# A change to a kernel

A Trainium2 kernel in raw Bass. Each change is traced through the code before it is run; then its result is given, and at the end why.

## The inputs

The reference program's inputs, by name, type and shape:

~~~text
x: float32 [2, 64, 1024]
ctx_4096: float32 [2, 1024, 1024]
L0_xattn_x1_scale: float32 [1]
L0_xattn_x1_zp: float32 [1]
L0_xattn_x2_scale: float32 [1]
L0_xattn_x2_zp: float32 [1]
L0_attn_Wq: float32 [1024, 1024]
L0_attn_Wk: float32 [256, 1024]
L0_attn_Wv: float32 [256, 1024]
L0_attn_Wo: float32 [1024, 1024]
L0_ffn_qweight: int8 [1024, 1024]
L0_ffn_scales: float32 [1024]
L0_ffn_bias: float32 [1024]
L0_ffn_lora_A: float32 [16, 1024]
L0_ffn_lora_B: float32 [1024, 16]
~~~

## The kernel

This version passes the check below. Parts that the changes do not touch are left out, as marked.

~~~python
import struct
from contextlib import ExitStack
import concourse.bass as bass
from concourse import mybir
P = 128
B, T, E = 2, 64, 1024
KT = E // P
HALF = 512
HKV, DH = 8, 32
A, R = 2, 4
G = 4
LORA_R = 16
LORA_SCALE = 2.0
EPS = 1e-5
HIGH_BYTE = 0x64
HALF_BASE = 1024.0
HALF_FILL = struct.unpack("<f", bytes([0, HIGH_BYTE, 0, HIGH_BYTE]))[0]
FILLS = [(0, 4), (4, 4), (8, 4), (12, 4)]
UNITS = B * KT
WARM_0, WARM_1 = 2, 6
F32 = mybir.dt.float32
F32R = mybir.dt.float32r
BF16 = mybir.dt.bfloat16
F16 = mybir.dt.float16
U8 = mybir.dt.uint8
I8 = mybir.dt.int8
ALU = mybir.AluOpType
ACT = mybir.ActivationFunctionType
AX = mybir.AxisListType
PIECES = [(0, 2), (2, 2), (4, 4)]
OUT_PIECES = [(0, HALF), (HALF, HALF // 2), (HALF + HALF // 2, HALF // 2)]
WO_PIECES = [(0, 2 * P), (2 * P, 4 * P), (6 * P, 2 * P)]
WO_PAD = 16
def unit(b, k):
    return k * B + b
C_ID, C_COS, C_SIN, C_MASK = 0, P, P + DH, P + 2 * DH
C_ALL = P + 2 * DH + T
S1, S2, Z1, Z2 = range(4)
def build(nc, x, ctx_in, params, consts, wkvT, wqT, woT, qwT, aT, bT, bias, scales, out):
    with ExitStack() as es:
        def sb(name, shape, dt):
            return es.enter_context(nc.sbuf_tensor(name, shape, dt))
        def sem(name):
            return es.enter_context(nc.semaphore(name))
        def at(name, address, shape, dt):
            return nc.alloc_sbuf_tensor_at(name, shape, dt, offset=address)
        banks = es.enter_context(nc.psum_tensor("bank", [P, 8 * HALF], F32))
        bank = [banks[:, i * HALF:(i + 1) * HALF] for i in range(8)]
# ... lines 49 to 52 left out
        ctxq = sb("ctxq", [P, UNITS * E], F16)
# ... lines 54 to 59 left out
        sc = sb("sc", [P, 9], F32)
        z_u8 = sb("z_u8", [P, 1], U8)
        xs = sb("xs", [P, E], F32)
        x0r = sb("x0r", [P, E], F32)
        x1 = sb("x1", [P, E], F32)
        x1c = sb("x1c", [P, E], F32)
        nrm = sb("nrm", [P, E], F32)
        nT = sb("nT", [P, KT, P], F32)
        y_u8 = sb("y_u8", [P, E], U8)
        q1 = sb("q1", [P, E], BF16)
        q1T = sb("q1T", [P, KT, P], BF16)
        onesb = sb("onesb", [P, T], BF16)
        identb = sb("identb", [P, P], BF16)
        maskb = sb("maskb", [P, G, T], BF16)
        stats = sb("stats", [P, 2, 6], F32)
        mv = sb("mv", [P, 2], F32)
        psum = sb("psum", [P, 3, 3], F32)
        mean = sb("mean", [P, 3], F32)
        sqsum = sb("sqsum", [P, 3], F32)
        rs = sb("rs", [P, 3, 5], F32)
        rot_tab = sb("rot_tab", [P, 2 * DH], F32)
# ... lines 81 to 97 left out
        qw_words = late[:, 0:2 * E].bitcast(mybir.dt.int32).rearrange("p (k n) -> p k n", k=KT)
        qw8 = late[:, 0:2 * E].bitcast(I8).rearrange("p (k n) -> p k n", k=KT)
        qwf = at("qwf", wq_at, [P, KT, E], F32R)
# ... lines 101 to 111 left out
        rot = att[:, 7168:8192]
        qT = turned[:, 0:E].rearrange("p (k t) -> p k t", k=KT)
        cT = turned[:, E:2 * E].rearrange("p (k t) -> p k t", k=KT)
        base = turned[:, 2 * E:3 * E]
        outs = att[:, 0:E]
        sq_out = rot
        ident = cst[:, C_ID:C_ID + P]
        cos, sin = rot_tab[:, 0:DH], rot_tab[:, DH:2 * DH]
        XT = [None, [bank[0], bank[6], bank[1]], [bank[2], bank[3], bank[4]]]
        XP, XS = [bank[2], bank[3]], [bank[4], bank[5]]
        QP, KP, VP = bank[7], bank[5], bank[6]
        KTP, QTP = bank[0], [bank[1], bank[7]]
        SCO = [bank[2], bank[3], bank[4], bank[5]]
        score_pairs = [banks[:, (2 + 2 * j) * HALF:(4 + 2 * j) * HALF].rearrange("p (r n) -> p r n", r=2)
                       for j in range(2)]
        PTP = [bank[2], bank[4]]
        CTP, RIP = [[bank[0], bank[1]], [bank[3], bank[5]]], [bank[6], bank[7]]
        WOP = [bank[0], bank[1], bank[6]]
        FFP = [bank[5], bank[7], bank[1]]
        LDP = bank[0]
        LUP = [bank[6], bank[2]]
        s_par, s_cst, s_x = sem("par_loaded"), sem("ident_loaded"), sem("x_loaded")
        s_tabs = sem("rotary_and_mask_loaded")
        s_ctx = [sem(f"ctx{c}_loaded") for c in range(KT + 1)]
        s_wq = [sem(f"wq{c}_loaded") for c in range(4)]
        s_wkv = [sem(f"wkv{c}_loaded") for c in range(2)]
        s_wo = [sem(f"wo{c}_loaded") for c in range(4)]
        s_qw, s_scl, s_bia = sem("qw_loaded"), sem("scales_loaded"), sem("bias_loaded")
        s_aT, s_bT = sem("aT_loaded"), sem("bT_loaded")
        s_out = sem("out_stored")
        s_warm = sem("warm_ready")
        s_sc = sem("scalars_step")
        s_cb = sem("bf16_ident_ready")
        s_mb = sem("bf16_mask_ready")
        s_ones = sem("ones_ready")
        s_bn = sem("bn_stats_done")
        s_mv = sem("mean_var_ready")
        s_var = sem("variance_ready")
        s_sd = sem("deviation_ready")
        s_nw = sem("newton_step")
        s_n0 = sem("x_normed")
        s_y = sem("q1_rounded")
        s_q1 = sem("q1_ready")
        s_row = sem("rowconst_ready")
        s_x0r = sem("x0r_ready")
        s_q1t = sem("q1_transposed")
        s_q1T = sem("q1T_ready")
        s_u8 = sem("ctx_rounded")
        s_fill = [sem(f"high_bytes{c}_filled") for c in range(len(FILLS))]
        s_xs = sem("column_sums_done")
        s_xp = sem("cross_product_done")
        s_x1a = sem("x1_partial")
        s_x1 = sem("x1_ready")
        s_mean = sem("mean_ready")
        s_psum = sem("first_sums_added")
        s_cen = sem("centred")
        s_cena = sem("last_piece_centred")
        s_nt = sem("norm_transposed")
        s_nTa = sem("nT_first_half_ready")
        s_nTb = sem("nT_second_half_ready")
        s_sq = sem("squares_summed")
        s_tab = sem("rotation_tables_ready")
        s_q = sem("q_done")
# ... lines 175 to 187 left out
        s_pt = sem("exp_transposed")
        s_pT = sem("pT_ready")
# ... lines 190 to 195 left out
        s_cT = sem("cT_ready")
# ... lines 197 to 201 left out
        s_qwf = sem("qwf_ready")
# ... lines 203 to 206 left out
        block = es.enter_context(nc.Block())
        def halves():
            return [(h, slice(h * HALF, (h + 1) * HALF)) for h in range(2)]
        def fill(engine, c):
            u0, n = FILLS[c]
            words = ctxq[:, u0 * E:(u0 + n) * E].bitcast(F32)
            engine.memset(words, HALF_FILL).then_inc(s_fill[c], 1)
        @block.sync
        def _(sp):
            sp.dma_start(xs[:, :], x).then_inc(s_x, 16)
            ctx_v = ctx_in.rearrange("b (k p) n -> p k b n", p=P)
            raw_v = raw[:, :].rearrange("p (k b n) -> p k b n", k=KT, b=B)
            for k in range(KT - 1):
                sp.dma_start(raw_v[:, k], ctx_v[:, k]).then_inc(s_ctx[k], 16)
            for h, cols in halves():
                sp.dma_start(raw_v[:, KT - 1, :, cols], ctx_v[:, KT - 1, :, cols]).then_inc(s_ctx[KT - 1 + h], 16)
            sp.dma_start(cst[:, P:C_ALL], consts[:, P:C_ALL]).then_inc(s_tabs, 16)
            wkv_v = wkvT.rearrange("(k p) n -> p k n", p=P)
            for c in range(2):
                sp.dma_start(wkv[:, 4 * c:4 * c + 4, :], wkv_v[:, 4 * c:4 * c + 4, :]).then_inc(s_wkv[c], 16)
            wq_v = wqT.rearrange("(k p) n -> p k n", p=P)
            for c in range(4):
                h, kk = divmod(c, 2)
                ks, ns = slice(4 * kk, 4 * kk + 4), slice(h * HALF, (h + 1) * HALF)
                sp.dma_start(wq[:, ks, ns], wq_v[:, ks, ns]).then_inc(s_wq[c], 16)
            sp.dma_start(aTs[:, :, :], aT.rearrange("p (k n) -> p k n", k=KT)).then_inc(s_aT, 16)
            wo_v = woT.rearrange("(k p) n -> p k n", p=P)
            sp.wait_ge(s_u8, UNITS + 2)
            sp.dma_start(qw_words, qwT.rearrange("(k p) n -> p k n", p=P)).then_inc(s_qw, 16)
            for c in range(4):
                sp.dma_start(wo[:, 2 * c:2 * c + 2, :], wo_v[:, 2 * c:2 * c + 2, :]).then_inc(s_wo[c], 16)
            sp.dma_start(bia, bias.partition_broadcast(P)).then_inc(s_bia, 16)
            for j in range(P // LORA_R):
                sp.dma_start(bTs[j * LORA_R:(j + 1) * LORA_R, :], bT).then_inc(s_bT, 16)
            sp.dma_start(scl, scales.partition_broadcast(P)).then_inc(s_scl, 16)
            for j, (at0, n) in enumerate(OUT_PIECES):
                sp.wait_ge(s_fin, j + 1)
                sp.dma_start(out[:, at0:at0 + n], outs[:, at0:at0 + n]).then_inc(s_out, 16)
            sp.wait_ge(s_out, 16 * len(OUT_PIECES))
        @block.scalar
        def _(act):
            act.dma_start(par[:, :], params).then_inc(s_par, 16)
            act.dma_start(ident, consts[:, C_ID:C_ID + P]).then_inc(s_cst, 16)
            def deviation(i):
                act.wait_ge(s_var, i + 1)
                nc.scalar.activation(rs[:, i, 1:2], rs[:, i, 0:1], ACT.Sqrt).then_inc(s_sd, 1)
            def squares(i):
                if i == 1:
                    act.wait_ge(s_cen, 2)
                    act.wait_ge(s_cena, 1)
                else:
                    act.wait_ge(s_x2, len(WO_PIECES))
                nc.scalar.activation(sq_out, nrm[:, :], ACT.Square, accum_out=sqsum[:, i:i + 1]).then_inc(s_sq, 1)
            def centre_last(i, src):
                act.wait_ge(s_mean, i)
                nc.scalar.activation(nrm[:, HALF:E], src[:, HALF:E], ACT.Identity,
                                     bias=mean[:, i:i + 1]).then_inc(s_cena, 1)
            act.wait_ge(s_warm, 1)
            nc.scalar.activation(warm[:, :], warm[:, :], ACT.Sqrt).then_inc(s_warm, 1)
            deviation(0)
            act.wait_ge(s_y, 1)
            nc.scalar.activation(q1[:, :], y_u8[:, :], ACT.Identity, bias=sc[:, 3:4],
                                 accum_out=rowsum[:, 0:1]).then_inc(s_q1, 1)
            act.wait_ge(s_q1t, 1)
            nc.scalar.activation(q1T[:, :, :], XT[1][0][:, :].bitcast(BF16), ACT.Copy).then_inc(s_q1T, 1)
            act.wait_ge(s_tabs, 16)
            nc.scalar.activation(maskb[:, :, :], cst[:, C_MASK:C_MASK + T].unsqueeze(1).to_broadcast([P, G, T]),
                                 ACT.Copy).then_inc(s_mb, 1)
            centre_last(1, x1)
            for j, (k, n) in enumerate(PIECES[0:2]):
                act.wait_ge(s_nt, j + 1)
                nc.scalar.activation(nT[:, k:k + n, :], XT[1][j][:, 0:n * P], ACT.Copy).then_inc(s_nTa, 1)
            squares(1)
            deviation(1)
            nc.scalar.activation(warm[:, :], warm[:, :], ACT.Exp).then_inc(s_warm, 1)
            act.wait_ge(s_kt, 1)
            nc.scalar.activation(kT[:, :, :], KTP[:, 0:2 * P], ACT.Copy).then_inc(s_kT, 1)
            def take_queries(a):
                act.wait_ge(s_qt, a + 1)
                nc.scalar.activation(qT[:, 4 * a:4 * a + 4, :], QTP[a][:, :], ACT.Copy).then_inc(s_qT, 1)
            def exponent(a, j):
                act.wait_ge(s_sub, 2 * a + j + 1)
                nc.scalar.activation(eS[:, a, 2 * j:2 * j + 2], sS[:, a, 2 * j:2 * j + 2], ACT.Exp,
                                     scale=float(DH) ** -0.5).then_inc(s_exp, 1)
            def take_pT(a, j):
                act.wait_ge(s_pt, 2 * a + j + 1)
                nc.scalar.activation(pT[:, a, 2 * j:2 * j + 2], PTP[j][:, :], ACT.Copy).then_inc(s_pT, 1)
            def take_inverse(a):
                act.wait_ge(s_rt, a + 1)
                nc.scalar.activation(ripS[:, a], RIP[a][:, :], ACT.Copy).then_inc(s_rip, 1)
            def widen_weights(h, ks):
                act.wait_ge(s_qw, 16)
                act.wait_ge(s_q, h + 1)
                cols = slice(h * HALF, (h + 1) * HALF)
                nc.scalar.activation(qwf[:, ks, cols], qw8[:, ks, cols], ACT.Copy).then_inc(s_qwf, 1)
            def sum_wo(k):
                act.wait_ge(s_wo[k // 2], 16)
                if k >= 2:
                    act.wait_ge(s_ws, k - 1)
                nc.scalar.activation(unused[k % 2], wo[:, k, :], ACT.Copy,
                                     accum_out=wo_sum[:, k:k + 1]).then_inc(s_ws, 1)
            widen_weights(0, slice(0, 4))
            take_queries(0)
            act.wait_ge(s_v, 1)
            act.wait_ge(s_nw, 8)
            for b in range(B):
                toks = slice(b * T, (b + 1) * T)
                for x in range(2):
                    nc.scalar.activation(v2[x * T:(x + 1) * T, b, :], VP[toks, 0:2 * P], ACT.Copy,
                                         scale=rs[toks, 1, 4:5]).then_inc(s_v2, 1)
            widen_weights(0, slice(4, 8))
            exponent(0, 0)
            exponent(0, 1)
            take_pT(0, 0)
            take_pT(0, 1)
            take_inverse(0)
            for k in (0, 1):
                sum_wo(k)
            take_queries(1)
            for k in (2, 3):
                sum_wo(k)
            exponent(1, 0)
            exponent(1, 1)
            take_pT(1, 0)
            take_pT(1, 1)
            for k in (4, 5):
                sum_wo(k)
            take_inverse(1)
            for k in (6, 7):
                sum_wo(k)
            nc.scalar.activation(warm[:, :], warm[:, :], ACT.Sqrt).then_inc(s_warm, 1)
            widen_weights(1, slice(0, 4))
            widen_weights(1, slice(4, 8))
            for j, (at0, n) in enumerate(WO_PIECES):
                act.wait_ge(s_nt, len(PIECES) + j + 1)
                nc.scalar.activation(n_hi[:, at0 // P:(at0 + n) // P, :], XT[2][j][:, 0:n], ACT.Copy).then_inc(s_hi, 1)
            squares(2)
            deviation(2)
            act.wait_ge(s_ld, 1)
            nc.scalar.activation(lora[:, :], LDP[:, 0:P], ACT.Copy, scale=LORA_SCALE).then_inc(s_lh, 1)
        @block.gpsimd
        def _(pool):
            nc.gpsimd.memset(onesb[:, :], 1.0).then_inc(s_ones, 1)
            for c in (1, 2, 3):
                fill(nc.gpsimd, c)
            pool.wait_ge(s_row, 1)
            nc.gpsimd.tensor_scalar(x0r[:, :], xs[:, :], rowsum[:, 1:2], 0.0, ALU.add, ALU.add).then_inc(s_x0r, 1)
            pool.wait_ge(s_bT, 16 * (P // LORA_R))
            nc.gpsimd.tensor_copy(bF[:, :], bTs[:, :]).then_inc(s_bh, 1)
            pool.wait_ge(s_bh, 1)
            for q in (1, 3):
                rows = slice(q * P // 4, (q + 1) * P // 4)
                nc.gpsimd.tensor_tensor(bF[rows, :], bTs[rows, :], bF[rows, :], ALU.subtract).then_inc(s_bF, 1)
        @block.vector
        def _(dve):
            nc.vector.memset(warm[:, :], 1.0).then_inc(s_warm, 1)
            fill(nc.vector, 0)
            dve.wait_ge(s_par, 16)
            nc.vector.reciprocal(sc[:, 0:2], par[:, S1:S2 + 1])
            nc.vector.tensor_copy(z_u8[:, :], par[:, Z1:Z1 + 1])
            nc.vector.tensor_tensor(sc[:, 2:3], par[:, S1:S1 + 1], par[:, S2:S2 + 1], ALU.mult)
            nc.vector.tensor_scalar(sc[:, 4:5], par[:, Z2:Z2 + 1], HALF_BASE, None, ALU.add).then_inc(s_sc, 1)
            dve.wait_ge(s_sc, 1)
            nc.vector.tensor_scalar(sc[:, 3:4], z_u8[:, :], -1.0, None, ALU.mult)
            nc.vector.tensor_scalar(sc[:, 6:7], sc[:, 4:5], sc[:, 2:3], -1.0, ALU.mult, ALU.mult).then_inc(s_sc, 1)
            dve.wait_ge(s_sc, 2)
            nc.vector.tensor_tensor(sc[:, 8:9], par[:, Z1:Z1 + 1], sc[:, 3:4], ALU.add).then_inc(s_sc, 1)
            dve.wait_ge(s_sc, 3)
            nc.vector.tensor_scalar(sc[:, 5:6], sc[:, 8:9], sc[:, 2:3], -1.0, ALU.mult, ALU.mult)
            nc.vector.tensor_scalar(sc[:, 7:8], sc[:, 6:7], sc[:, 8:9], -float(E), ALU.mult, ALU.mult).then_inc(s_sc, 1)
            def newton(i):
                dve.wait_ge(s_sd, i + 1)
                nc.vector.reciprocal(rs[:, i, 2:3], rs[:, i, 1:2]).then_inc(s_nw, 1)
                dve.wait_ge(s_nw, 4 * i + 1)
                nc.vector.scalar_tensor_tensor(out=rs[:, i, 3:4], in0=rs[:, i, 2:3], scalar=rs[:, i, 0:1],
                                               in1=rs[:, i, 2:3], op0=ALU.mult, op1=ALU.mult).then_inc(s_nw, 1)
                dve.wait_ge(s_nw, 4 * i + 2)
                nc.vector.tensor_scalar(rs[:, i, 3:4], rs[:, i, 3:4], -0.5, 1.5, ALU.mult, ALU.add).then_inc(s_nw, 1)
                dve.wait_ge(s_nw, 4 * i + 3)
                nc.vector.tensor_tensor(rs[:, i, 4:5], rs[:, i, 3:4], rs[:, i, 2:3], ALU.mult).then_inc(s_nw, 1)
                dve.wait_ge(s_nw, 4 * i + 4)
            def centre(i, src, pieces):
                total = psum[:, i, 0:1]
                dve.wait_ge(s_x1, pieces)
                nc.vector.tensor_scalar(mean[:, i:i + 1], total, psum[:, i, pieces - 1:pieces], -1.0 / E,
                                        ALU.add, ALU.mult).then_inc(s_mean, 1)
                dve.wait_ge(s_mean, i)
                for k, n in PIECES[0:2]:
                    nc.vector.tensor_scalar(nrm[:, k * P:(k + n) * P], src[:, k * P:(k + n) * P], mean[:, i:i + 1],
                                            None, ALU.add).then_inc(s_cen, 1)
            def x2_centred(j):
                at0, n = WO_PIECES[j]
                cols = slice(at0, at0 + n)
                skip = 1 if j == 0 else 0
                dve.wait_ge(s_o, j + 1)
                nc.vector.tensor_tensor(nrm[:, cols], WOP[j][:, skip:skip + n], x1c[:, cols], ALU.add).then_inc(s_x2, 1)
            def split_low(j):
                k, n = WO_PIECES[j][0] // P, WO_PIECES[j][1] // P
                dve.wait_ge(s_hi, j + 1)
                nc.vector.tensor_tensor(n_lo[:, k:k + n, :], XT[2][j][:, 0:n * P].rearrange("p (k t) -> p k t", k=n),
                                        n_hi[:, k:k + n, :], ALU.subtract).then_inc(s_lo, 1)
            def variance(i):
                dve.wait_ge(s_sq, i)
                nc.vector.tensor_scalar(rs[:, i, 0:1], sqsum[:, i:i + 1], 1.0 / E, EPS,
                                        ALU.mult, ALU.add).then_inc(s_var, 1)
            dve.wait_ge(s_x, 16)
            for h, cols in halves():
                nc.vector.bn_stats(stats[:, h, :], xs[:, cols]).then_inc(s_bn, 1)
            dve.wait_ge(s_bn, 2)
            nc.vector.bn_aggr(mv[:, :], stats[:, :, :].rearrange("p a b -> p (a b)")).then_inc(s_mv, 1)
            dve.wait_ge(s_mv, 1)
            nc.vector.tensor_scalar(rs[:, 0, 0:1], mv[:, 1:2], EPS, None, ALU.add).then_inc(s_var, 1)
            newton(0)
            nc.vector.tensor_scalar(nrm[:, :], xs[:, :], mv[:, 0:1], rs[:, 0, 4:5],
                                    ALU.subtract, ALU.mult).then_inc(s_n0, 1)
            dve.wait_ge(s_sc, 4)
            dve.wait_ge(s_n0, 1)
            nc.vector.tensor_scalar(y_u8[:, :], nrm[:, :], sc[:, 0:1], par[:, Z1:Z1 + 1],
                                    ALU.mult, ALU.add).then_inc(s_y, 1)
            dve.wait_ge(s_cst, 16)
            nc.vector.tensor_copy(identb[:, :], ident).then_inc(s_cb, 1)
            def quantise(u, cols):
                src = raw[:, u * E:(u + 1) * E]
                to = ctx_bytes[:, u * E:(u + 1) * E, 0]
                nc.vector.tensor_scalar(to[:, cols], src[:, cols], sc[:, 1:2], par[:, Z2:Z2 + 1],
                                        ALU.mult, ALU.add).then_inc(s_u8, 1)
            for k in range(KT - 1):
                dve.wait_ge(s_ctx[k], 16)
                if k == 1:
                    dve.wait_ge(s_q1, 1)
                    nc.vector.tensor_scalar(rowsum[:, 1:2], rowsum[:, 0:1], sc[:, 6:7], sc[:, 7:8],
                                            ALU.mult, ALU.add).then_inc(s_row, 1)
                if k % 2 == 0:
                    dve.wait_ge(s_fill[k // 2], 1)
                for b in range(B):
                    quantise(unit(b, k), slice(0, E))
            for h, cols in halves():
                dve.wait_ge(s_ctx[KT - 1 + h], 16)
                for b in range(B):
                    quantise(unit(b, KT - 1), cols)
            dve.wait_ge(s_x0r, 1)
            for h, cols in halves():
                dve.wait_ge(s_xs, h + 1)
                nc.vector.scalar_tensor_tensor(out=x1[:, cols], in0=XS[h][:, :], scalar=sc[:, 5:6],
                                               in1=x0r[:, cols], op0=ALU.mult, op1=ALU.add).then_inc(s_x1a, 1)
                dve.wait_ge(s_x1a, h + 1)
                dve.wait_ge(s_xp, h + 1)
                nc.vector.scalar_tensor_tensor(out=x1[:, cols], in0=XP[h][:, :], scalar=sc[:, 2:3],
                                               in1=x1[:, cols], op0=ALU.mult, op1=ALU.add,
                                               accum_out=psum[:, 1, h:h + 1]).then_inc(s_x1, 1)
            centre(1, x1, 2)
            dve.wait_ge(s_nt, 3)
            nc.vector.tensor_copy(nT[:, 4:8, :], XT[1][2][:, :].rearrange("p (k t) -> p k t", k=4)).then_inc(s_nTb, 1)
            variance(1)
            newton(1)
            dve.wait_ge(s_tabs, 16)
            nc.vector.tensor_scalar(rot_tab[:, :], cst[:, C_COS:C_COS + 2 * DH], rs[:, 1, 4:5], None,
                                    ALU.mult).then_inc(s_tab, 1)
            def rotate(n, src, dst, tmp, heads):
                s4 = src.rearrange("p (h d) -> p h d", d=DH)
                d3 = dst.rearrange("p (h d) -> p h d", d=DH)
                t3 = tmp.rearrange("p (h d) -> p h d", d=DH)
                hd = DH // 2
                nc.vector.tensor_tensor(d3, s4, cos.unsqueeze(1).to_broadcast([P, heads, DH]), ALU.mult)
                nc.vector.tensor_tensor(t3[:, :, 0:hd], s4[:, :, hd:DH],
                                        sin[:, 0:hd].unsqueeze(1).to_broadcast([P, heads, hd]), ALU.mult)
                nc.vector.tensor_tensor(t3[:, :, hd:DH], s4[:, :, 0:hd],
                                        sin[:, hd:DH].unsqueeze(1).to_broadcast([P, heads, hd]),
                                        ALU.mult).then_inc(s_rp, 1)
                dve.wait_ge(s_rp, n + 1)
                nc.vector.tensor_tensor(dst, dst, tmp, ALU.add).then_inc(s_rk, 1)
            dve.wait_ge(s_tab, 1)
            dve.wait_ge(s_k, 1)
            rotate(0, KP[:, 0:2 * P], kr[:, :], rot[:, HALF:HALF + 2 * P], 8)
            dve.wait_ge(s_q, 1)
            rotate(1, QP[:, :], qr[:, 0:HALF], rot[:, 0:HALF], 16)
            dve.wait_ge(s_aT, 16)
# ... lines 484 to 487 left out
            nc.vector.tensor_tensor(a_parts[:, :, :, 1, :], a_rep, a_parts[:, :, :, 0, :],
                                    ALU.subtract).then_inc(s_aF, 1)
            def shift(a, j):
                n = 2 * a + j + 1
                dve.wait_ge(s_s, a + 1)
                s4 = score_pairs[j][:, :, 0:2 * P].rearrange("p r (i t) -> p r i t", i=G)
                top = rmax[:, a, 2 * j:2 * j + 2]
                nc.vector.tensor_reduce(top, s4, AX.X, ALU.max).then_inc(s_max, 1)
                dve.wait_ge(s_max, n)
                nc.vector.tensor_tensor(sS[:, a, 2 * j:2 * j + 2], s4, top.unsqueeze(3).to_broadcast([P, 2, G, T]),
                                        ALU.subtract).then_inc(s_sub, 1)
            def inverse_sums(a):
                for j in range(2):
                    dve.wait_ge(s_exp, 2 * a + j + 1)
                    nc.vector.tensor_reduce(rsum[:, a, 2 * j:2 * j + 2], eS[:, a, 2 * j:2 * j + 2], AX.X,
                                            ALU.add).then_inc(s_sum, 1)
                dve.wait_ge(s_sum, 2 * a + 2)
                nc.vector.reciprocal(rinv[:, a], rsum[:, a]).then_inc(s_inv, 1)
                dve.wait_ge(s_inv, a + 1)
                by_head = rinv[:, a].rearrange("p r i -> p i r").unsqueeze(3).to_broadcast([P, G, R, DH])
                nc.vector.tensor_copy(rinvX[:, a, :].rearrange("p (i r d) -> p i r d", i=G, d=DH),
                                      by_head).then_inc(s_rX, 1)
            def normalise(a):
                dve.wait_ge(s_c, a + 1)
                dve.wait_ge(s_rip, a + 1)
                for x in range(2):
                    nc.vector.tensor_tensor(cT[:, 4 * a + x:4 * a + 4:2, :],
                                            CTP[a][x][:, 0:2 * P].rearrange("p (m t) -> p m t", m=2),
                                            ripS[:, a, x:G:2, :], ALU.mult).then_inc(s_cT, 1)
            shift(0, 0)
            shift(0, 1)
            inverse_sums(0)
            dve.wait_ge(s_q, 2)
            rotate(2, QP[:, :], qr[:, HALF:E], rot[:, HALF:E], 16)
            normalise(0)
            shift(1, 0)
            shift(1, 1)
            inverse_sums(1)
            normalise(1)
            dve.wait_ge(s_o, 1)
            nc.vector.tensor_scalar(mean[:, 2:3], WOP[0][:, 0:1], -1.0 / E, mean[:, 1:2],
                                    ALU.mult, ALU.add).then_inc(s_mean, 1)
            dve.wait_ge(s_mean, 2)
            nc.vector.tensor_scalar(x1c[:, :], x1[:, :], mean[:, 2:3], None, ALU.add).then_inc(s_x1c, 1)
            dve.wait_ge(s_x1c, 1)
            x2_centred(0)
# ... lines 534 to 540 left out
            nc.vector.scalar_tensor_tensor(out=base[:, :], in0=nrm[:, :], scalar=mean[:, 2:3], in1=bia,
                                           op0=ALU.subtract, op1=ALU.add).then_inc(s_x2b, 1)
            variance(2)
            newton(2)
            low = slice(P // 2, P)
            dve.wait_ge(s_lh, 1)
            nc.vector.scalar_tensor_tensor(out=lora[low, :], in0=LDP[low, 0:P], scalar=LORA_SCALE, in1=lora[low, :],
                                           op0=ALU.mult, op1=ALU.subtract).then_inc(s_lora, 1)
            def scaled(j):
                at0, n = OUT_PIECES[j]
                cols = slice(at0, at0 + n)
                dve.wait_ge(s_ff, j + 1)
                nc.vector.scalar_tensor_tensor(out=outs[:, cols], in0=FFP[j][:, 0:n], scalar=rs[:, 2, 4:5],
                                               in1=scl[:, cols], op0=ALU.mult, op1=ALU.mult).then_inc(s_t, 1)
            def final(j):
                at0, n = OUT_PIECES[j]
                cols = slice(at0, at0 + n)
                dve.wait_ge(s_t, j + 1)
                dve.wait_ge(s_xl, 2)
                nc.vector.tensor_tensor(outs[:, cols], outs[:, cols], base[:, cols], ALU.add).then_inc(s_fin, 1)
            dve.wait_ge(s_scl, 16)
            scaled(0)
            dve.wait_ge(s_x2b, 1)
            for h, cols in halves():
                dve.wait_ge(s_lu, h + 1)
                nc.vector.scalar_tensor_tensor(out=base[:, cols], in0=LUP[h][:, :], scalar=rs[:, 2, 4:5],
                                               in1=base[:, cols], op0=ALU.mult, op1=ALU.add).then_inc(s_xl, 1)
            final(0)
            for j in (1, 2):
                scaled(j)
                final(j)
        @block.tensor
        def _(pe):
            def keep_warm(n, spare):
                for _ in range(n):
                    nc.tensor.matmul(spare[:, 0:HALF], identb[:, :], q1[:, 0:HALF], start=True, stop=True)
            pe.wait_ge(s_cb, 1)
            pe.wait_ge(s_q1, 1)
            q1p = XT[1][0][:, :].bitcast(BF16)
            for k in range(KT):
                last = nc.tensor.transpose(q1p[:, k * P:(k + 1) * P], q1[:, k * P:(k + 1) * P], identb[:, :])
            last.then_inc(s_q1t, 1)
            pe.wait_ge(s_q1T, 1)
            pe.wait_ge(s_ones, 1)
            def cross(k, h):
                for dst, lhsT, done in ((XS, lambda toks: onesb[:, :], s_xs), (XP, lambda toks: q1T[:, k, toks], s_xp)):
                    for b in range(B):
                        toks = slice(b * T, (b + 1) * T)
                        at0 = unit(b, k) * E + h * HALF
                        last = nc.tensor.matmul(dst[h][toks, :], lhsT(toks), ctxq[:, at0:at0 + HALF],
                                                start=(k == 0), stop=(k == KT - 1))
                    if k == KT - 1:
                        last.then_inc(done, 1)
            for k in range(KT - 1):
                pe.wait_ge(s_u8, B * (k + 1))
                for h in range(2):
                    cross(k, h)
                if k >= KT - 3:
                    keep_warm(WARM_0, bank[6])
            for h in range(2):
                pe.wait_ge(s_u8, B * (KT + h))
                cross(KT - 1, h)
            pe.wait_ge(s_cst, 16)
            keep_warm(WARM_1, bank[6])
            def transpose_centred():
                for j, (k, n) in enumerate(PIECES):
                    if j < 2:
                        pe.wait_ge(s_cen, j + 1)
                    else:
                        pe.wait_ge(s_cena, 1)
                    for m in range(n):
                        last = nc.tensor.transpose(XT[1][j][:, m * P:(m + 1) * P], nrm[:, (k + m) * P:(k + m + 1) * P],
                                                   ident)
                    last.then_inc(s_nt, 1)
            def project(dst, weight, k0, k1):
                for k in range(k0, k1):
                    last = nc.tensor.matmul(dst, nT[:, k, :], weight(k), start=(k == 0), stop=(k == KT - 1))
                return last
            def open_scores(r):
                nc.tensor.matmul(SCO[r][:, 0:2 * P], identb[:, :], maskb[:, :, :].rearrange("p i t -> p (i t)"),
                                 start=True, stop=False, skip_group_check=True)
            def queries(a, k0, k1):
                cols = slice(a * HALF, (a + 1) * HALF)
                return project(QP[:, :], lambda k: wq[:, k, cols], k0, k1)
            def transpose_queries(a):
                for i in range(G):
                    last = nc.tensor.transpose(QTP[a][:, i * P:(i + 1) * P],
                                               qr[:, (4 * a + i) * P:(4 * a + i + 1) * P], ident)
                last.then_inc(s_qt, 1)
            def scores(a):
                for pair in range(2):
                    for i in range(G):
                        for b in range(B):
                            for r in range(2 * pair, 2 * pair + 2):
                                rows, toks = slice(r * DH, (r + 1) * DH), slice(b * T, (b + 1) * T)
                                last = nc.tensor.matmul(SCO[r][toks, i * T:(i + 1) * T], qT[rows, 4 * a + i, toks],
                                                        kT[rows, a, toks], start=False, stop=True,
                                                        skip_group_check=True)
                last.then_inc(s_s, 1)
            def transpose_exp(a, j):
                pe.wait_ge(s_exp, 2 * a + j + 1)
                for r in range(2):
                    for m in range(2):
                        block = eS[:, a, 2 * j + r, 2 * m:2 * m + 2].rearrange("p x t -> p (x t)")
                        last = nc.tensor.transpose(PTP[j][:, (2 * r + m) * P:(2 * r + m + 1) * P], block, ident)
                last.then_inc(s_pt, 1)
            def attend(a):
                pe.wait_ge(s_pT, 2 * a + 2)
                for b in range(B):
                    toks = slice(b * T, (b + 1) * T)
                    for r in range(R):
                        heads = slice(a * P + r * DH, a * P + (r + 1) * DH)
                        for x in range(2):
                            rows = slice(x * T, (x + 1) * T)
                            dst = CTP[a][x][r * DH:(r + 1) * DH, 0:2 * P].rearrange("p (m t) -> p m t", m=2)
                            last = nc.tensor.matmul(dst[:, :, toks], v2[rows, b, heads], pT[rows, a, r, :, toks],
                                                    start=(b == 0), stop=True, skip_group_check=True)
                last.then_inc(s_c, 1)
            def transpose_inverse(a):
                pe.wait_ge(s_rX, a + 1)
                for i in range(G):
                    last = nc.tensor.transpose(RIP[a][:, i * P:(i + 1) * P], rinvX[:, a, i * P:(i + 1) * P], ident)
                last.then_inc(s_rt, 1)
            def output(a, j, k0, k1):
                at0, n = WO_PIECES[j]
                row0 = WO_PAD + at0
                if j == 0:
                    pe.wait_ge(s_ws, 4 * a + 4)
                    row0, n = row0 - 1, n + 1
                for k in range(4 * a + k0, 4 * a + k1):
                    last = nc.tensor.matmul(WOP[j][:, 0:n], cT[:, k, :], wo_row[:, k, row0:row0 + n],
                                            start=(k == 0), stop=(k == KT - 1))
                if 4 * a + k1 == KT:
                    last.then_inc(s_o, 1)
            def transpose_x2(j):
                k, n = WO_PIECES[j][0] // P, WO_PIECES[j][1] // P
                pe.wait_ge(s_x2, j + 1)
                for m in range(n):
                    last = nc.tensor.transpose(XT[2][j][:, m * P:(m + 1) * P], nrm[:, (k + m) * P:(k + m + 1) * P],
                                               ident)
                last.then_inc(s_nt, 1)
            pe.wait_ge(s_mb, 1)
            for h in range(2):
# ... lines 684 to 691 left out
            pe.wait_ge(s_wkv[1], 16)
            project(KP[:, 0:2 * P], lambda k: wkv[:, k, 0:2 * P], 4, KT).then_inc(s_k, 1)
            pe.wait_ge(s_wq[0], 16)
            queries(0, 0, 4)
            pe.wait_ge(s_wq[1], 16)
            queries(0, 4, KT).then_inc(s_q, 1)
            pe.wait_ge(s_rk, 1)
            for a in range(A):
                last = nc.tensor.transpose(KTP[:, a * P:(a + 1) * P], kr[:, a * P:(a + 1) * P], ident)
            last.then_inc(s_kt, 1)
            project(VP[:, 0:2 * P], lambda k: wkv[:, k, 2 * P:4 * P], 0, KT).then_inc(s_v, 1)
            pe.wait_ge(s_rk, 2)
            transpose_queries(0)
            pe.wait_ge(s_wq[2], 16)
            queries(1, 0, 1)
            for r in (2, 3):
                open_scores(r)
            pe.wait_ge(s_kT, 1)
            pe.wait_ge(s_qT, 1)
            scores(0)
            queries(1, 1, 4)
            pe.wait_ge(s_wq[3], 16)
            queries(1, 4, 6)
            transpose_exp(0, 0)
            queries(1, 6, 7)
            transpose_exp(0, 1)
            queries(1, 7, KT).then_inc(s_q, 1)
            pe.wait_ge(s_v2, 2 * B)
            attend(0)
            transpose_inverse(0)
            pe.wait_ge(s_rk, 3)
            transpose_queries(1)
            for r in range(R):
                open_scores(r)
            pe.wait_ge(s_qT, 2)
            scores(1)
            pe.wait_ge(s_cT, 2)
            for c in range(2):
                pe.wait_ge(s_wo[c], 16)
            output(0, 1, 0, 4)
            transpose_exp(1, 0)
            transpose_exp(1, 1)
            output(0, 2, 0, 4)
            attend(1)
            output(0, 0, 0, 4)
            transpose_inverse(1)
            pe.wait_ge(s_cT, 4)
            for c in (2, 3):
                pe.wait_ge(s_wo[c], 16)
            output(1, 0, 0, 4)
            output(1, 1, 0, 4)
            transpose_x2(0)
            output(1, 2, 0, 2)
            transpose_x2(1)
            output(1, 2, 2, 4)
            def product(n, src, j, k0, k1):
                at0, cols = OUT_PIECES[j]
                for k in range(k0, k1):
                    last = nc.tensor.matmul(FFP[j][:, 0:cols], src[:, k, :], qwf[:, k, at0:at0 + cols],
                                            start=(n == 0 and k == 0), stop=(n == 1 and k == KT - 1))
                if n == 1:
                    last.then_inc(s_ff, 1)
            def lora_down(n, src):
                for k in range(KT):
                    last = nc.tensor.matmul(LDP[:, 0:P], aF[:, k, :], src[:, k, :],
                                            start=(n == 0 and k == 0), stop=(n == 1 and k == KT - 1))
                if n == 1:
                    last.then_inc(s_ld, 1)
            pe.wait_ge(s_qwf, 4)
            pe.wait_ge(s_hi, 2)
            product(0, n_hi, 0, 0, 4)
# ... lines 763 to 792 left out
def kernel(**inputs):
# ... lines 794 to 800 left out
    consts = _np.concatenate([_np.eye(P, dtype=f)] + [_np.tile(t, (B, 1)) for t in (cos, sin, mask)], 1)
    def rows(n):
        return _np.asarray(inputs[n])
# ... lines 804 to 822 left out
    args = [nc.dram_tensor(k, v.shape, _mybir.dt.from_np(v.dtype), kind="ExternalInput").ap()
            for k, v in arrays.items()]
    out = nc.dram_tensor("out_dram", (P, E), F32, kind="ExternalOutput").ap()
# ... lines 826 to 829 left out
~~~

## The check

Each version is built for the chip and then run in the instruction-level simulator with its race detector on. The run must end, and the outputs must be finite and agree with the reference within bounds. A version can fail by a data race, a semaphore race, a deadlock, NaN or inf, wrong values, a read of memory that it has not written, or a refusal by the build. The simulator fills memory that was never written with NaN and refuses most reads of bytes that still belong to an earlier tile.

## Change 1, to the kernel above

~~~diff
--- before.py
+++ after.py
@@ -17,7 +17,7 @@
 HALF_FILL = struct.unpack("<f", bytes([0, HIGH_BYTE, 0, HIGH_BYTE]))[0]
 FILLS = [(0, 4), (4, 4), (8, 4), (12, 4)]
 UNITS = B * KT
-WARM_0, WARM_1 = 2, 6
+WARM_UP, WARM_0, WARM_1, WARM_2, WARM_3 = 30, 2, 6, 2, 4
 F32 = mybir.dt.float32
 F32R = mybir.dt.float32r
 BF16 = mybir.dt.bfloat16
@@ -68,7 +68,7 @@
         y_u8 = sb("y_u8", [P, E], U8)
         q1 = sb("q1", [P, E], BF16)
         q1T = sb("q1T", [P, KT, P], BF16)
-        onesb = sb("onesb", [P, T], BF16)
+        shift_parts = sb("shift_parts", [P, 2, T], F16)
         identb = sb("identb", [P, P], BF16)
         maskb = sb("maskb", [P, G, T], BF16)
         stats = sb("stats", [P, 2, 6], F32)
@@ -118,7 +118,7 @@
         ident = cst[:, C_ID:C_ID + P]
         cos, sin = rot_tab[:, 0:DH], rot_tab[:, DH:2 * DH]
         XT = [None, [bank[0], bank[6], bank[1]], [bank[2], bank[3], bank[4]]]
-        XP, XS = [bank[2], bank[3]], [bank[4], bank[5]]
+        XP = [bank[2], bank[3]]
         QP, KP, VP = bank[7], bank[5], bank[6]
         KTP, QTP = bank[0], [bank[1], bank[7]]
         SCO = [bank[2], bank[3], bank[4], bank[5]]
@@ -143,7 +143,7 @@
         s_sc = sem("scalars_step")
         s_cb = sem("bf16_ident_ready")
         s_mb = sem("bf16_mask_ready")
-        s_ones = sem("ones_ready")
+        s_parts = sem("zero_point_rest_split")
         s_bn = sem("bn_stats_done")
         s_mv = sem("mean_var_ready")
         s_var = sem("variance_ready")
@@ -158,9 +158,7 @@
         s_q1T = sem("q1T_ready")
         s_u8 = sem("ctx_rounded")
         s_fill = [sem(f"high_bytes{c}_filled") for c in range(len(FILLS))]
-        s_xs = sem("column_sums_done")
         s_xp = sem("cross_product_done")
-        s_x1a = sem("x1_partial")
         s_x1 = sem("x1_ready")
         s_mean = sem("mean_ready")
         s_psum = sem("first_sums_added")
@@ -232,9 +230,9 @@
             sp.dma_start(aTs[:, :, :], aT.rearrange("p (k n) -> p k n", k=KT)).then_inc(s_aT, 16)
             wo_v = woT.rearrange("(k p) n -> p k n", p=P)
             sp.wait_ge(s_u8, UNITS + 2)
-            sp.dma_start(qw_words, qwT.rearrange("(k p) n -> p k n", p=P)).then_inc(s_qw, 16)
             for c in range(4):
                 sp.dma_start(wo[:, 2 * c:2 * c + 2, :], wo_v[:, 2 * c:2 * c + 2, :]).then_inc(s_wo[c], 16)
+            sp.dma_start(qw_words, qwT.rearrange("(k p) n -> p k n", p=P)).then_inc(s_qw, 16)
             sp.dma_start(bia, bias.partition_broadcast(P)).then_inc(s_bia, 16)
             for j in range(P // LORA_R):
                 sp.dma_start(bTs[j * LORA_R:(j + 1) * LORA_R, :], bT).then_inc(s_bT, 16)
@@ -294,18 +292,12 @@
             def take_inverse(a):
                 act.wait_ge(s_rt, a + 1)
                 nc.scalar.activation(ripS[:, a], RIP[a][:, :], ACT.Copy).then_inc(s_rip, 1)
-            def widen_weights(h, ks):
-                act.wait_ge(s_qw, 16)
-                act.wait_ge(s_q, h + 1)
-                cols = slice(h * HALF, (h + 1) * HALF)
-                nc.scalar.activation(qwf[:, ks, cols], qw8[:, ks, cols], ACT.Copy).then_inc(s_qwf, 1)
             def sum_wo(k):
                 act.wait_ge(s_wo[k // 2], 16)
                 if k >= 2:
                     act.wait_ge(s_ws, k - 1)
                 nc.scalar.activation(unused[k % 2], wo[:, k, :], ACT.Copy,
                                      accum_out=wo_sum[:, k:k + 1]).then_inc(s_ws, 1)
-            widen_weights(0, slice(0, 4))
             take_queries(0)
             act.wait_ge(s_v, 1)
             act.wait_ge(s_nw, 8)
@@ -314,29 +306,25 @@
                 for x in range(2):
                     nc.scalar.activation(v2[x * T:(x + 1) * T, b, :], VP[toks, 0:2 * P], ACT.Copy,
                                          scale=rs[toks, 1, 4:5]).then_inc(s_v2, 1)
-            widen_weights(0, slice(4, 8))
+            sum_wo(0)
             exponent(0, 0)
+            take_pT(0, 0)
             exponent(0, 1)
-            take_pT(0, 0)
             take_pT(0, 1)
+            sum_wo(1)
             take_inverse(0)
-            for k in (0, 1):
+            for k in (2, 3, 4):
                 sum_wo(k)
             take_queries(1)
-            for k in (2, 3):
+            for k in (5, 6):
                 sum_wo(k)
             exponent(1, 0)
+            take_pT(1, 0)
             exponent(1, 1)
-            take_pT(1, 0)
             take_pT(1, 1)
-            for k in (4, 5):
-                sum_wo(k)
+            sum_wo(7)
             take_inverse(1)
-            for k in (6, 7):
-                sum_wo(k)
             nc.scalar.activation(warm[:, :], warm[:, :], ACT.Sqrt).then_inc(s_warm, 1)
-            widen_weights(1, slice(0, 4))
-            widen_weights(1, slice(4, 8))
             for j, (at0, n) in enumerate(WO_PIECES):
                 act.wait_ge(s_nt, len(PIECES) + j + 1)
                 nc.scalar.activation(n_hi[:, at0 // P:(at0 + n) // P, :], XT[2][j][:, 0:n], ACT.Copy).then_inc(s_hi, 1)
@@ -346,11 +334,15 @@
             nc.scalar.activation(lora[:, :], LDP[:, 0:P], ACT.Copy, scale=LORA_SCALE).then_inc(s_lh, 1)
         @block.gpsimd
         def _(pool):
-            nc.gpsimd.memset(onesb[:, :], 1.0).then_inc(s_ones, 1)
             for c in (1, 2, 3):
                 fill(nc.gpsimd, c)
             pool.wait_ge(s_row, 1)
             nc.gpsimd.tensor_scalar(x0r[:, :], xs[:, :], rowsum[:, 1:2], 0.0, ALU.add, ALU.add).then_inc(s_x0r, 1)
+            pool.wait_ge(s_qw, 16)
+            for h, cols in halves():
+                pool.wait_ge(s_q, h + 1)
+                for ks in (slice(0, 4), slice(4, 8)):
+                    nc.gpsimd.tensor_copy(qwf[:, ks, cols], qw8[:, ks, cols]).then_inc(s_qwf, 1)
             pool.wait_ge(s_bT, 16 * (P // LORA_R))
             nc.gpsimd.tensor_copy(bF[:, :], bTs[:, :]).then_inc(s_bh, 1)
             pool.wait_ge(s_bh, 1)
@@ -372,7 +364,7 @@
             dve.wait_ge(s_sc, 2)
             nc.vector.tensor_tensor(sc[:, 8:9], par[:, Z1:Z1 + 1], sc[:, 3:4], ALU.add).then_inc(s_sc, 1)
             dve.wait_ge(s_sc, 3)
-            nc.vector.tensor_scalar(sc[:, 5:6], sc[:, 8:9], sc[:, 2:3], -1.0, ALU.mult, ALU.mult)
+            nc.vector.tensor_scalar(sc[:, 5:6], sc[:, 8:9], -1.0, None, ALU.mult)
             nc.vector.tensor_scalar(sc[:, 7:8], sc[:, 6:7], sc[:, 8:9], -float(E), ALU.mult, ALU.mult).then_inc(s_sc, 1)
             def newton(i):
                 dve.wait_ge(s_sd, i + 1)
@@ -430,6 +422,10 @@
                 to = ctx_bytes[:, u * E:(u + 1) * E, 0]
                 nc.vector.tensor_scalar(to[:, cols], src[:, cols], sc[:, 1:2], par[:, Z2:Z2 + 1],
                                         ALU.mult, ALU.add).then_inc(s_u8, 1)
+            rest = sc[:, 5:6].to_broadcast([P, T])
+            nc.vector.tensor_copy(shift_parts[:, 0, :], rest).then_inc(s_parts, 1)
+            dve.wait_ge(s_parts, 1)
+            nc.vector.tensor_tensor(shift_parts[:, 1, :], rest, shift_parts[:, 0, :], ALU.subtract).then_inc(s_parts, 1)
             for k in range(KT - 1):
                 dve.wait_ge(s_ctx[k], 16)
                 if k == 1:
@@ -446,13 +442,9 @@
                     quantise(unit(b, KT - 1), cols)
             dve.wait_ge(s_x0r, 1)
             for h, cols in halves():
-                dve.wait_ge(s_xs, h + 1)
-                nc.vector.scalar_tensor_tensor(out=x1[:, cols], in0=XS[h][:, :], scalar=sc[:, 5:6],
-                                               in1=x0r[:, cols], op0=ALU.mult, op1=ALU.add).then_inc(s_x1a, 1)
-                dve.wait_ge(s_x1a, h + 1)
                 dve.wait_ge(s_xp, h + 1)
                 nc.vector.scalar_tensor_tensor(out=x1[:, cols], in0=XP[h][:, :], scalar=sc[:, 2:3],
-                                               in1=x1[:, cols], op0=ALU.mult, op1=ALU.add,
+                                               in1=x0r[:, cols], op0=ALU.mult, op1=ALU.add,
                                                accum_out=psum[:, 1, h:h + 1]).then_inc(s_x1, 1)
             centre(1, x1, 2)
             dve.wait_ge(s_nt, 3)
@@ -517,9 +509,9 @@
             shift(0, 0)
             shift(0, 1)
             inverse_sums(0)
+            normalise(0)
             dve.wait_ge(s_q, 2)
             rotate(2, QP[:, :], qr[:, HALF:E], rot[:, HALF:E], 16)
-            normalise(0)
             shift(1, 0)
             shift(1, 1)
             inverse_sums(1)
@@ -581,16 +573,17 @@
                 last = nc.tensor.transpose(q1p[:, k * P:(k + 1) * P], q1[:, k * P:(k + 1) * P], identb[:, :])
             last.then_inc(s_q1t, 1)
             pe.wait_ge(s_q1T, 1)
-            pe.wait_ge(s_ones, 1)
+            pe.wait_ge(s_parts, 2)
             def cross(k, h):
-                for dst, lhsT, done in ((XS, lambda toks: onesb[:, :], s_xs), (XP, lambda toks: q1T[:, k, toks], s_xp)):
+                for n, lhsT in enumerate((lambda toks: shift_parts[:, 0, :], lambda toks: shift_parts[:, 1, :],
+                                          lambda toks: q1T[:, k, toks])):
                     for b in range(B):
                         toks = slice(b * T, (b + 1) * T)
                         at0 = unit(b, k) * E + h * HALF
-                        last = nc.tensor.matmul(dst[h][toks, :], lhsT(toks), ctxq[:, at0:at0 + HALF],
-                                                start=(k == 0), stop=(k == KT - 1))
-                    if k == KT - 1:
-                        last.then_inc(done, 1)
+                        last = nc.tensor.matmul(XP[h][toks, :], lhsT(toks), ctxq[:, at0:at0 + HALF],
+                                                start=(k == 0 and n == 0), stop=(k == KT - 1 and n == 2))
+                if k == KT - 1:
+                    last.then_inc(s_xp, 1)
             for k in range(KT - 1):
                 pe.wait_ge(s_u8, B * (k + 1))
                 for h in range(2):
@@ -710,31 +703,35 @@
             pe.wait_ge(s_qT, 1)
             scores(0)
             queries(1, 1, 4)
+            transpose_exp(0, 0)
             pe.wait_ge(s_wq[3], 16)
-            queries(1, 4, 6)
-            transpose_exp(0, 0)
-            queries(1, 6, 7)
+            queries(1, 4, 5)
             transpose_exp(0, 1)
-            queries(1, 7, KT).then_inc(s_q, 1)
+            queries(1, 5, 6)
             pe.wait_ge(s_v2, 2 * B)
             attend(0)
             transpose_inverse(0)
+            queries(1, 6, KT).then_inc(s_q, 1)
+            pe.wait_ge(s_cT, 2)
+            for c in range(2):
+                pe.wait_ge(s_wo[c], 16)
+            output(0, 1, 0, 3)
             pe.wait_ge(s_rk, 3)
             transpose_queries(1)
             for r in range(R):
                 open_scores(r)
+            output(0, 1, 3, 4)
             pe.wait_ge(s_qT, 2)
             scores(1)
-            pe.wait_ge(s_cT, 2)
-            for c in range(2):
-                pe.wait_ge(s_wo[c], 16)
-            output(0, 1, 0, 4)
+            output(0, 2, 0, 4)
+            output(0, 0, 0, 1)
             transpose_exp(1, 0)
+            output(0, 0, 1, 4)
             transpose_exp(1, 1)
-            output(0, 2, 0, 4)
+            keep_warm(WARM_2, bank[4])
             attend(1)
-            output(0, 0, 0, 4)
             transpose_inverse(1)
+            keep_warm(WARM_3, bank[4])
             pe.wait_ge(s_cT, 4)
             for c in (2, 3):
                 pe.wait_ge(s_wo[c], 16)
~~~

### Trace

1. Hunks in the diff's order.
- Constants: `WARM_UP, WARM_2, WARM_3` are added.
- `onesb` is replaced by `shift_parts` [P, 2, T] F16, `XS` (banks 4 and 5) is dropped, and `s_ones`, `s_xs`, `s_x1a` give way to `s_parts`.
- SP: the `qw_words` load moves behind the four `wo` loads.
- ACT: `widen_weights` goes, `sum_wo` calls are redistributed, and `take_pT(a, 0)` moves before `exponent(a, 1)`.
- Pool: the ones memset goes; four `tensor_copy` from `qw8` to `qwf` are added.
- DVE: `sc[:, 5:6]` loses its factor `sc[:, 2:3]`, two instructions fill `shift_parts`, x1 takes one instruction per half, and `normalise(0)` precedes `rotate(2, ...)`.
- PE: `cross` accumulates three products in `XP[h]`, the attention section is reordered, and `keep_warm(WARM_2, bank[4])` and `keep_warm(WARM_3, bank[4])` are added.

2. Is `shift_parts` written before it is read? DVE passes `dve.wait_ge(s_sc, 4)` before `y_u8`, so it reads `sc[:, 5:6]` after the fourth `s_sc` increment. That increment sits on the instruction behind the sc5 write on the same DVE queue, which is strict FIFO. The first copy increments `s_parts` to 1 and DVE waits for it. The subtraction raises it to 2, and PE has `pe.wait_ge(s_parts, 2)`. Both slices have [P, 64] F16, legal as a stationary operand beside F16 `ctxq`. Order holds.

3. Does the folded arithmetic still give x1? Previously x1 = XS·(−rest·s1s2) + x0r + XP·s1s2. Now the bank holds XP − rest·XS, and DVE multiplies by `sc[:, 2:3]` and adds `x0r`. The two are equal. The high and low F16 parts carry the rest closely. `sc[:, 7:8]` depends on sc6 and sc8, not sc5, so it is unchanged.

4. Accumulation in `cross`: for h=0, k=0, n=0, b=0 starts partitions 0–63 and b=1 starts 64–127, which are different quadrants. By the Trainium skill's PSUM page, `first_mm` clears only the quadrants written, so neither clears the other. A middle k such as 3 never starts. At k=7, n=2, b=1 the last matmul stops and increments `s_xp`, to 1 for h=0 and 2 for h=1. DVE waits for h+1. `x0r` is covered by `dve.wait_ge(s_x0r, 1)`. The removed `s_x1a` wait protected a re-read of x1 that no longer exists.

5. Pool widening: `qwf` lies at `wq_at`. Half 0 is written after `s_q` reaches 1, once queries(0) has completed; half 1 after 2, once `queries(1, 6, KT)` has completed. `qw8` is covered by `s_qw` 16. Two copies per half give `s_qwf` = 4, which PE's wait needs. All operands are SBUF, so the GpSimd ban on PSUM is not touched. The later `bF` work has its own semaphore, `s_bF`; its consumer is in lines left out.

6. Could the new order deadlock? PE runs `transpose_exp(0, 0)`, `transpose_exp(0, 1)`, `attend(0)` and `transpose_inverse(0)` before the last queries. ACT does exponent(0,0), take_pT(0,0), exponent(0,1), take_pT(0,1), sum_wo(1), take_inverse(0). Their waits are `s_sub` 1 and 2 and `s_pt` 1 and 2, each met by work ahead. DVE's normalise(0) waits for `s_c` 1 and `s_rip` 1, neither dependent on `s_q` 2. PE then raises `s_q` to 2 and waits for `s_cT` 2. `output(0, 0, 0, 1)` needs `s_ws` 4, and ACT's sums 0–4 precede take_queries(1). No cycle appears.

7. Banks in the first group. `attend(0)` writes banks 0 and 1. `KTP` and `QTP[0]` were taken before, as `s_kT` and `s_qT` were waited for. `transpose_inverse(0)` writes bank 6 after `s_v2` 4, so VP has been read. The open query group sits alone in bank 7. `output(0, 1, 0, 3)` writes bank 1 after `s_cT` 2, and normalise(0) has read it. `output(0, 2, 0, 4)` writes bank 6; take_inverse(0) finished, since normalise waited for `s_rip`. The second `open_scores` on banks 2–5 follows `attend(0)`'s `s_pT` 2. These are ordered.

8. Banks in the second group. `transpose_exp(1, 0)` waits for `s_exp` 3 and writes bank 2, whose scores shift(1,0) has read. `transpose_exp(1, 1)` waits for `s_exp` 4, writes `PTP[1]`, which is bank 4, and raises `s_pt` to 4. The next PE instructions come from `keep_warm(WARM_2, bank[4])`: two matmuls with start=True into `spare[:, 0:HALF]`, all 512 columns and 128 partitions of bank 4. What has emptied the bank by then? The reader is ACT's `take_pT(1, 1)`: `act.wait_ge(s_pt, 4)`, then `nc.scalar.activation(pT[...], PTP[j][:, :], ACT.Copy)` and an increment of `s_pT` to 4.

9. Does PE wait for that read? `keep_warm` has no wait. The last PE wait before it is `s_exp` 4, which exponent(1,1) raises before take_pT(1,1) on ACT. The wait for `s_pT` 4 stands in `attend(1)`, behind the warm matmuls. So ACT's read and PE's write of bank 4 are unordered. The PSUM page names a TensorE write with a ScalarE read on one bank × quadrant as a collision, and the transposed exponents can also be overwritten by `identb` times `q1`. This is a race in every run.

10. Does the other warm call do the same? `keep_warm(WARM_3, bank[4])` follows `attend(1)`, whose wait for `s_pT` 4 covers the read. The bank's next use, `XT[2][2]`, is a later PE write. CTP[1] uses banks 3 and 5, and RIP[1] uses bank 7. That call is ordered.

11. Remaining places: `WARM_UP` is not used in the printed lines. The SP reorder only delays `qw_words`, and `s_qw` guards it. The overlay addresses of `late` and `wo` are in left-out lines and decide nothing here.

12. Forecast: the missing order between the WARM_2 matmuls and `take_pT(1, 1)` on bank 4 does not depend on schedule, and the race detector should report it before any comparison of values. Nothing earlier was found to fail.

Verdict before the run: it fails with a data race (chance of passing: 3 in 100).

### Result

The version failed with a data race.

~~~text
PsumBankConflict: PSUM bank conflict (core 0): Activation READ(bank) and the earlier PE WRITE(bank) both use PSUM bank 4, partitions 0-31, and nothing orders them: the earlier instruction is PE instruction #286 and engine Activation is only synchronized with PE instructions through #284.
Prior Instruction I-761 :  PE Matmult out=[dt.float32@bank_set+2048:[[4096, 128], [1, 512]]] in=[dt.bfloat16@q1_set:[[1024, 128], [1, 512]], dt.bfloat16@identb_set:[[128, 128], [1, 128]]] start_tensor_calc=True stop_tensor_calc=True tile_size=(128, 128) tile_position=(0, 0) 
Current Instruction I-172 : ACT Activation wait:S[exp_transposed]>=4 out=[dt.float32@ctxq_set+5632:[[8192, 128], [1, 512]]] in=[dt.float32@bank_set+2048:[[4096, 128], [1, 512]], 0, 1, 0] func=ActivationFunctionType.Copy  update:S[pT_ready]++1
~~~

## Trying a fix

Steps 8 and 9 found it: PE I-761, #286, is a `WARM_2` matmul into bank 4 (offset 2048); Activation I-172 is `take_pT(1, 1)`, ordered only through #284 by `exp_transposed` 4. The warm pair needs an idle bank; bank 7 qualifies, since `s_rk` 3 and `s_qT` 2 precede.

~~~diff
--- before.py
+++ after.py
@@ -729,5 +729,5 @@
             output(0, 0, 1, 4)
             transpose_exp(1, 1)
-            keep_warm(WARM_2, bank[4])
+            keep_warm(WARM_2, bank[7])
             attend(1)
             transpose_inverse(1)
~~~

Bank 7's latest readers, `rotate(2, ...)` and `take_queries(1)`, are behind waits that PE has passed; its next writer is `transpose_inverse(1)` on the same PE queue, which overwrites all 512 columns before `s_rt` 2. `WARM_3` stays behind `s_pT` 4. No count or space changes. The remaining risk is a later fault that this stop hid, such as an overlay in left-out lines that relied on ACT's order with the widening now on Pool. Chance of passing: 83 in 100.

The patched version passed the check.

The run confirms that bank 7 is free for the two `WARM_2` matmuls and that no later fault was hidden in the simulator, the overlays that the forecast feared included; it was not run on a chip. The patch cures the fault, adds no wait, and keeps the overlap of the warm matmuls with `take_pT(1, 1)`. Nothing of the change is given up, and `WARM_3` needs no mending.

## Why change 1 failed

The rule that decides the case is the PSUM page of the Trainium skill: accesses of two engines must be ordered by bank and quadrant. Before the change, PE did not write bank 4 between `transpose_exp(1, 1)` and the `s_pT` wait in `attend(1)`; the `transpose_x2` call that writes the bank later stands in left-out lines.

A chip would be exposed too (not run): by the same page, a TensorE write that meets a ScalarE read raises `PSUM_COLLISION` and can return wrong data.

The trace in hindsight. The forecast was right. Step 9 decided it, and steps 8 and 10 hold. Step 6 lists ACT's waits incompletely: `take_inverse(0)` also needs `s_rt` 1 and the sums need `s_wo`, but PE and SP supply both without a cycle. Step 11 sets aside overlay addresses in left-out lines, and step 5 leaves the `s_bF` consumer unseen. The failure message does not settle those; the patched version's pass shows only that the simulator found no fault in the `shift_parts`, Pool widening and reordering changes, which it keeps.

To carry over. When filler matmuls are added to keep TensorE busy, find the earlier accesses of other engines to the quadrants of the spare PSUM bank that the filler writes, and check that a TensorE wait that orders each of them, directly or through other waits, stands before the filler, not behind it.
